# A change to a kernel

A Trainium2 kernel in raw Bass. Each change is traced through the code before it is run; then its result is given, and at the end why.

## The inputs

From the reference program:

~~~python
kernel_name = 'mk_cond_resid_d2_seqx_r4_488e15'
~~~

The reference program's inputs, by name, type and shape:

~~~text
x: float32 [4, 512, 256]
cond_1024: float32 [4, 256]
L0_cond_base_up: float32 [256, 256]
L0_cond_base_down: float32 [256, 256]
L0_cond_ln_gamma: float32 [256]
L0_cond_ln_beta: float32 [256]
L0_cond_W1: float32 [256, 256]
L0_cond_bias1: float32 [256]
L0_cond_W2: float32 [256, 8192]
L0_cond_bias2: float32 [8192]
L1_cond_Wx: float32 [256, 256]
L1_cond_Wh: float32 [256, 256]
L1_cond_b: float32 [256]
~~~

## The kernel

This version passes the check below. Parts that the changes do not touch are left out, as marked.

~~~python
from contextlib import ExitStack
import concourse.bass as bass
from concourse import mybir
F32 = mybir.dt.float32
BF16 = mybir.dt.bfloat16
ALU = mybir.AluOpType
ACT = mybir.ActivationFunctionType
AX = mybir.AxisListType
P = 128
RANK = 8
LN_EPS = 1e-5
TS = 16
PAIR = 2 * TS
NPART = 3
def adaptive_lowrank_then_recurrence(nc, x, cond, base_up, base_down, ln_gamma, ln_beta, W1, bias1, W2,
                                     bias2, Wx, Wh, b_rnn, out):
    B, T, D = x.shape
    K2 = D // P
    NTYPE = 4
    A1, B1, A2, B2 = range(NTYPE)
    Q = B * RANK
    WCOL = D * RANK
    CH = 512
    NCH = WCOL // CH
    NTT = T // P
    NTILE = T // TS
    NPAIR = NTILE // 2
# ... lines 28 to 33 stand in the diff
        def sb(name, shape, dt=F32):
            return ctx.enter_context(nc.sbuf_tensor(name, shape, dt))
        def sem(name):
            return ctx.enter_context(nc.semaphore(name))
        bank = [ctx.enter_context(nc.psum_tensor(f"bank{i}", [P, 512], F32)) for i in range(8)]
        cond_sb = sb("cond_sb", [B, D])
        gamma_sb = sb("gamma_sb", [B, D])
        beta_sb = sb("beta_sb", [B, D])
        w1_sb = sb("w1_sb", [P, K2, D])
        bias1_sb = sb("bias1_sb", [P, K2])
        bias2_sb = sb("bias2_sb", [NTYPE, WCOL])
        w2_sb = sb("w2_sb", [P, K2, NTYPE, WCOL])
        x_sb = sb("x_sb", [P, B, NTT, D])
        up_sb = sb("up_sb", [P, K2, D])
        down_sb = sb("down_sb", [P, K2, D])
        wx_sb = sb("wx_sb", [P, K2, D])
        wh_sb = sb("wh_sb", [P, K2, D])
        b_rows = sb("b_rows", [NPART, D])
        zeros = sb("zeros", [P, P])
        ident = sb("ident", [P, P])
        sel3 = sb("sel3", [P, P // RANK, RANK])
        rmask = sb("rmask", [P, RANK])
        bmask = sb("bmask", [P, B])
        quadrant = sb("quadrant", [NTYPE, NTYPE, Q])
# ... lines 58 to 62 left out
        cn = sb("cn", [B, D])
        eps_sb = sb("eps_sb", [B, 1])
        cT = sb("cT", [P, K2, B])
        gT = sb("gT", [P, K2, B])
# ... lines 67 to 72 stand in the diff
        upT = sb("upT", [P, K2, D])
# ... lines 74 to 80 stand in the diff
        wres = sb("wres", [P, 2, K2, D])
        b_part = sb("b_part", [NPART, 2, D], BF16)
        b_res = sb("b_res", [NPART, 2, D])
        b3 = sb("b3", [NPART, NPART, D])
# ... lines 85 to 92 stand in the diff
        y_sb = sb("y_sb", [P, K2, B, PAIR])
        o_sb = sb("o_sb", [P, D])
        h_hi = h_ring.bitcast(BF16).rearrange("p k s (b w) -> p k s b w", w=2)[:, :, :, :, 1]
        h_start_hi = h_start[:].bitcast(BF16).rearrange("p k (b w) -> p k b w", w=2)[:, :, :, 1]
        r_hi = r_ring[:].bitcast(BF16).rearrange("p k s (b w) -> p k s b w", w=2)[:, :, :, :, 1]
        ld_cond = sem("ld_cond")
# ... lines 99 to 105 stand in the diff
        ld_b = sem("ld_b")
        ld_rnn = sem("ld_rnn")
        const_ready = sem("const_ready")
        pool_step = sem("pool_step")
        dve_step = sem("dve_step")
        quadrant_ready = sem("quadrant_ready")
        var_ready = sem("var_ready")
        std_ready = sem("std_ready")
        cn_ready = sem("cn_ready")
        condT_ready = sem("condT_ready")
# ... lines 116 to 122 stand in the diff
        tr_moved = sem("tr_moved")
# ... lines 124 to 142 stand in the diff
        pad_ready = sem("pad_ready")
        xp1_ready = sem("xp1_ready")
        xr_ready = sem("xr_ready")
        xp2_ready = sem("xp2_ready")
        xp3_ready = sem("xp3_ready")
        h_ready = sem("h_ready")
# ... lines 149 to 151 left out
        y_ready = sem("y_ready")
        yT_ready = sem("yT_ready")
        o_ready = sem("o_ready")
# ... lines 155 to 168 stand in the diff
            return h_start[:, k] if pair == 0 and s == 0 else h_ring[:, k, slot(pair, s - 1)]
# ... lines 170 to 200 stand in the diff
                    sp.dma_start(out[b, bass.ds(done_pair * PAIR, PAIR), :],
                                 o_sb[PAIR * b:PAIR * (b + 1), :]).then_inc(out_done, 16)
            def output(pair, first, last):
                if not first:
                    write_pair(pair - 1)
                if last:
                    write_pair(pair)
            over_pairs(output)
            sp.wait_ge(out_done, 16 * B * NPAIR)
        @block.gpsimd
        def _(pool):
            nc.gpsimd.memset(zeros[:], 0.0).then_inc(pool_step, 1)
            nc.gpsimd.memset(ones[:], 1.0).then_inc(const_ready, 1)
            nc.gpsimd.memset(b3h[:], 0.0).then_inc(pool_step, 1)
            nc.gpsimd.memset(eps_sb[:], LN_EPS).then_inc(const_ready, 1)
            pool.wait_ge(pool_step, 2)
# ... lines 217 to 223 left out
            nc.gpsimd.tensor_copy(quadrant[:], ident[0:NTYPE, 0:NTYPE].unsqueeze(2).broadcast_to(
                [NTYPE, NTYPE, Q])).then_inc(quadrant_ready, 1)
            count = [2]
            def then_wait(ins):
                count[0] += 1
                ins.then_inc(pool_step, 1)
                pool.wait_ge(pool_step, count[0])
            def parts(src, dst):
                then_wait(nc.gpsimd.tensor_copy(dst[0][:], src[:]))
                then_wait(nc.gpsimd.tensor_tensor(wres[:, 0], src[:], dst[0][:], ALU.subtract))
                then_wait(nc.gpsimd.tensor_copy(dst[1][:], wres[:, 0]))
                then_wait(nc.gpsimd.tensor_tensor(wres[:, 1], wres[:, 0], dst[1][:], ALU.subtract))
                return nc.gpsimd.tensor_copy(dst[2][:], wres[:, 1])
            nc.gpsimd.memset(h_start[:, :, B:W], 0.0).then_inc(pad_ready, 1)
            nc.gpsimd.memset(r_ring[:, :, :, B:W], 0.0).then_inc(pad_ready, 1)
            nc.gpsimd.memset(l_ring[:, :, :, B:W], 0.0).then_inc(pad_ready, 1)
            pool.wait_ge(ld_b, 16)
            then_wait(nc.gpsimd.tensor_copy(b_part[:, 0], b_rows[:]))
            then_wait(nc.gpsimd.tensor_tensor(b_res[:, 0], b_rows[:], b_part[:, 0], ALU.subtract))
            then_wait(nc.gpsimd.tensor_copy(b_part[:, 1], b_res[:, 0]))
            then_wait(nc.gpsimd.tensor_tensor(b_res[:, 1], b_res[:, 0], b_part[:, 1], ALU.subtract))
            row = ident[0:NPART, 0:NPART]
            then_wait(nc.gpsimd.tensor_scalar(b3[:, 0], b_part[:, 0], row[:, 0:1], None, ALU.mult))
            then_wait(nc.gpsimd.tensor_scalar(b3[:, 1], b_part[:, 1], row[:, 1:2], None, ALU.mult))
            then_wait(nc.gpsimd.tensor_scalar(b3[:, 2], b_res[:, 1], row[:, 2:3], None, ALU.mult))
            then_wait(nc.gpsimd.tensor_tensor(b3[:, 0], b3[:, 0], b3[:, 1], ALU.add))
            nc.gpsimd.tensor_tensor(b3h[0:NPART], b3[:, 0], b3[:, 2], ALU.add).then_inc(bp_ready, 1)
            pool.wait_ge(ld_rnn, 32)
# ... lines 252 to 302 stand in the diff
            def move_rows(done_pair):
                act.wait_ge(yT_ready, K2 * (done_pair + 1))
# ... lines 305 to 325 stand in the diff
        @block.vector
        def _(dve):
            steps = [0]
            def then_wait(ins):
                steps[0] += 1
                ins.then_inc(dve_step, 1)
                dve.wait_ge(dve_step, steps[0])
            dve.wait_ge(ld_cond, 16)
            then_wait(nc.vector.bn_stats(stats[:], cond_sb[:]))
            nc.vector.bn_aggr(mv[:], stats[:]).then_inc(var_ready, 1)
            dve.wait_ge(std_ready, 1)
            then_wait(nc.vector.reciprocal(rstd[:], std[:]))
            then_wait(nc.vector.tensor_scalar(cn[:], cond_sb[:], mv[:, 0:1], rstd[:], ALU.subtract, ALU.mult))
            dve.wait_ge(ld_gb, 32)
            then_wait(nc.vector.tensor_tensor(cn[:], cn[:], gamma_sb[:], ALU.mult))
            nc.vector.tensor_tensor(cn[:], cn[:], beta_sb[:], ALU.add).then_inc(cn_ready, 1)
            dve.wait_ge(const_ready, 4)
            nc.vector.tensor_reduce(rmask[:], sel3[:].rearrange("p q r -> p r q"), AX.X, ALU.add)
            then_wait(nc.vector.tensor_reduce(bmask[:], sel3[:].rearrange("p (j b) r -> p b j r", b=B), AX.XY,
                                              ALU.add))
            dve.wait_ge(cT_psum, 1)
            nc.vector.tensor_copy(cT[:].rearrange("p k b -> p (k b)"),
                                  bank[7][:, 16:16 + K2 * B]).then_inc(cT_ready, 1)
            dve.wait_ge(g_ready, 2)
            nc.vector.tensor_copy(gRep[:], gT[:].unsqueeze(3).broadcast_to([P, K2, B, RANK])).then_inc(grep_ready, 1)
            DC = CH // RANK
            def keep_rank(h, c):
                rows = slice(Q * min(HALVES[h]), Q * min(HALVES[h]) + 2 * Q)
                dve.wait_ge(w_ready[h], c + 1)
                tmp = wmul[rows, c % 2].rearrange("p (d r) -> p d r", r=RANK)
# ... lines 356 to 394 stand in the diff
                                        ALU.subtract).then_inc(xr_ready, 1)
# ... lines 396 to 402 stand in the diff
            def output_sum(p, col0, in_pair):
                if p == 0 and not (isinstance(in_pair, int) and in_pair == 0):
                    dve.wait_ge(yT_ready, K2 * in_pair)
                for k in range(K2):
                    last = nc.vector.tensor_tensor(
                        y_sb[:, k, :, TS * p:TS * (p + 1)],
# ... lines 409 to 417 stand in the diff
                                                state_hi_before(pair, s, k)[:, 0:B],
                                                ALU.subtract).then_inc(r_ready, 1)
                    for k in range(K2):
                        dve.wait_ge(r_ready, 2 * PAIR * pair + 2 * s + k + 1)
# ... lines 422 to 469 stand in the diff
                    for j in HALVES[h]:
                        last = nc.tensor.matmul(bank[c][Q * j:Q * (j + 1), :],
                                                gRep[:, k].rearrange("p b r -> p (b r)"),
# ... lines 473 to 556 stand in the diff
                if halves[0] == 0 and pairs[0] == (0, 0):
                    nc.tensor.matmul(zb, b3h[:, P * m:P * (m + 1)], ones[:], start=True, stop=False,
                                     skip_group_check=True)
                for k in halves:
                    for w, v in pairs:
                        rhs = xp[v][:, k].rearrange("p (t q b) -> p t q b", q=2, b=B)[:, :, q, :]
                        nc.tensor.matmul(zb, wxp[w][:, k, P * m:P * (m + 1)], rhs, start=False, stop=False,
                                         skip_group_check=True)
            def output_transpose(done_pair, n):
                if n == 0:
                    pe.wait_ge(y_ready, 2 * done_pair + 2)
                    if not (isinstance(done_pair, int) and done_pair == 0):
# ... lines 569 to 577 stand in the diff
                        n = B if stop else W
                        return nc.tensor.matmul(zbank(p, q, m)[:, col0:col0 + n], whp[part][:, k, P * m:P * (m + 1)],
                                                rhs[:, 0:n],
                                                start=False, stop=stop, skip_group_check=True)
                    for k in range(K2):
                        pe.wait_ge(h_ready, done + k + 1)
                        for m in range(K2):
                            for part in range(NPART):
                                product(part, k, m, state_hi_before(pair, s, k))
                    pe.wait_ge(r_ready, done + 1)
# ... lines 588 to 590 left out
                    pe.wait_ge(r_ready, done + 2)
                    for part in range(2):
                        product(part, 1, 0, r_hi[:, 1, q, :])
                    pe.wait_ge(l_ready, done + 1)
                    product(0, 0, 0, l_ring[:, 0, q, :])
                    pe.wait_ge(l_ready, done + 2)
                    product(0, 1, 0, l_ring[:, 1, q, :], stop=True).then_inc(z_ready, 1)
                    for part in range(2):
                        product(part, 1, 1, r_hi[:, 1, q, :])
                    product(0, 0, 1, l_ring[:, 0, q, :])
# ... lines 601 to 614 stand in the diff
            pe.wait_ge(wxp_ready, 1)
            pe.wait_ge(bp_ready, 1)
            for arrived, pairs in ((xp1_ready, PAIRS6[0:3]), (xp2_ready, PAIRS6[3:5]), (xp3_ready, PAIRS6[5:6])):
                pe.wait_ge(arrived, 1)
                for q in range(2):
                    for m in range(K2):
                        input_products(0, q, m, range(K2), pairs)
# ... lines 622 to 642 left out
~~~

## The check

Each version is built for the chip and then run in the instruction-level simulator with its race detector on. The run must end, and the outputs must be finite and agree with the reference within bounds. A version can fail by a data race, a semaphore race, a deadlock, NaN or inf, wrong values, a read of memory that it has not written, or a refusal by the build. The simulator fills memory that was never written with NaN and refuses most reads of bytes that still belong to an earlier tile.

## Change 1, to the kernel above

~~~diff
--- before.py
+++ after.py
@@ -28,6 +28,8 @@
     RING = 2 * PAIR
     TC = TS * B
     W = 52
+    HQ = P // 2
+    WARM = 16
     assert B * PAIR == P
     assert Q == 32 and K2 == 2 and D == 256 and T == 512 and NCH == 4
     with ExitStack() as ctx:
@@ -67,6 +69,8 @@
         gRep = sb("gRep", [P, K2, B, RANK])
         wmul = sb("wmul", [P, 2, CH])
         fac = sb("fac", [P, D])
+        a2T = sb("a2T", [P, K2, Q])
+        b1T = sb("b1T", [P, K2, Q])
         facm = sb("facm", [P, B, D])
         b1m = sb("b1m", [Q, B, D])
         b2s = sb("b2s", [P, D])
@@ -74,7 +78,10 @@
         wd = sb("wd", [P, B, K2, D])
         wu = sb("wu", [P, B, K2, D])
         xT = sb("xT", [P, K2, B, T])
-        midT = x_sb[:].rearrange("p b n d -> p b (n d)").rearrange("p b (k t) -> p b k t", k=K2)
+        u_sb = sb("u_sb", [P, B, P])
+        v_sb = sb("v_sb", [Q, 2, B, HQ])
+        mid0 = sb("mid0", [P, K2, B, P])
+        mid_fill = sb("mid_fill", [P, K2, P])
         x2T = sb("x2T", [P, K2, T * B])
         whp = [sb(f"whp{i}", [P, K2, D], BF16) for i in range(NPART)]
         wxp = [sb(f"wxp{i}", [P, K2, D], BF16) for i in range(NPART)]
@@ -85,8 +92,8 @@
         b3h = sb("b3h", [P, D], BF16)
         xp = [sb(f"xp{i}", [P, K2, TC], BF16) for i in range(NPART)]
         x_res = sb("x_res", [P, K2, TC])
-        h_ring = w2_sb[:, 0].rearrange("p j n -> p (j n)")[:, 0:K2 * RING * W].rearrange(
-            "p (k s w) -> p k s w", k=K2, w=W)
+        h_ring = w2_sb[:, :, A2:].rearrange("p k j n -> p k (j n)")[:, :, 0:RING * W].rearrange(
+            "p k (s w) -> p k s w", w=W)
         h_start = sb("h_start", [P, K2, W])
         r_ring = sb("r_ring", [P, K2, 2, W])
         l_ring = sb("l_ring", [P, K2, 2, W], BF16)
@@ -99,7 +106,7 @@
         ld_gb = sem("ld_gb")
         ld_w1 = sem("ld_w1")
         ld_bias2 = sem("ld_bias2")
-        ld_x = [sem(f"ld_x{b}") for b in range(B)]
+        ld_x = [sem(f"ld_x{n}") for n in range(NTT)]
         ld_down = sem("ld_down")
         ld_up = sem("ld_up")
         ld_w2 = [[[sem(f"ld_w2_{h}_{c}_{k}") for k in range(K2)] for c in range(NCH)] for h in range(2)]
@@ -116,7 +123,6 @@
         cT_psum = sem("cT_psum")
         cT_ready = sem("cT_ready")
         hpre_ready = sem("hpre_ready")
-        h0_ready = sem("h0_ready")
         g_ready = sem("g_ready")
         grep_ready = sem("grep_ready")
         tr_ready = sem("tr_ready")
@@ -124,19 +130,30 @@
         upT_psum = sem("upT_psum")
         upT_ready = sem("upT_ready")
         w_ready = [sem(f"w_ready{h}") for h in range(2)]
-        a2_ready = sem("a2_ready")
-        b1_ready = sem("b1_ready")
-        b2_ready = sem("b2_ready")
-        wd_psum = sem("wd_psum")
-        wd_ready = sem("wd_ready")
-        wu_psum = sem("wu_psum")
-        wu_ready = sem("wu_ready")
+        fac_ready = [sem(f"fac_ready{h}") for h in range(2)]
+        a2T_psum = sem("a2T_psum")
+        a2T_ready = sem("a2T_ready")
+        b1T_psum = sem("b1T_psum")
+        b1T_ready = sem("b1T_ready")
+        u_psum = sem("u_psum")
+        u_ready = sem("u_ready")
+        v_psum = sem("v_psum")
+        v_ready = sem("v_ready")
         mid_psum = sem("mid_psum")
         mid_ready = sem("mid_ready")
         up_psum = sem("up_psum")
-        x2_ready = sem("x2_ready")
         x2_first = sem("x2_first")
         x2_rest = sem("x2_rest")
+        a2m_ready = sem("a2m_ready")
+        b1m_ready = sem("b1m_ready")
+        low_psum = sem("low_psum")
+        low_moved = sem("low_moved")
+        rows_psum = sem("rows_psum")
+        rows_moved = sem("rows_moved")
+        fmid_psum = sem("fmid_psum")
+        fmid_ready = sem("fmid_ready")
+        fup_psum = sem("fup_psum")
+        x2_fill = sem("x2_fill")
         whp_ready = sem("whp_ready")
         wxp_ready = sem("wxp_ready")
         bp_ready = sem("bp_ready")
@@ -155,14 +172,6 @@
         out_done = sem("out_done")
         block = ctx.enter_context(nc.Block())
         HALVES = ((A2, B2), (A1, B1))
-        def tr_bank(g):
-            return bank[4 + g % 2]
-        def low_bank(b):
-            return bank[6 + b % 2]
-        def mid_bank(b, m):
-            return bank[4 + 2 * (b % 2) + m]
-        def up_bank(b, n):
-            return bank[2 * b + n]
         def slot(pair, s):
             return (PAIR * pair + s) % RING
         def state_before(pair, s, k):
@@ -170,31 +179,45 @@
         def state_hi_before(pair, s, k):
             return h_start_hi[:, k] if pair == 0 and s == 0 else h_hi[:, k, slot(pair, s - 1)]
         SUMS, TURN, ROWS, PREFETCH = 3, 4, 5, 8
-        FIRST, PIECES, PIECE0 = 64, 2, 3
+        LOW, UNIT, ROWS_STEP = 1, 3, 12
+        NUNIT = B * (NTT - 1)
+        REST = {2: 2, 4: 5, 6: 6}
+        def unit_of(tile):
+            return 1 + (tile - UNIT) // B, (tile - UNIT) % B
+        def is_unit(tile):
+            return UNIT <= tile < UNIT + NUNIT
         def zbank(p, q, m):
             return bank[4 * p + 2 * q + m]
+        def low_out(tile, s):
+            return bank[4 * (1 - tile % 2) + 1 + s % 3][:, P:P + D]
+        def fmid_out(tile, m):
+            return bank[4 * (1 - tile % 2) + 1 + m][:, P:2 * P]
+        def fup_out(tile, n):
+            return bank[4 * (1 - tile % 2) + 3 - 2 * n][:, P:2 * P]
+        def rows_out(tile):
+            return bank[4 * (1 - tile % 2) + 1][:, 2 * P:4 * P]
         def over_pairs(body):
             for pair in range(NPAIR):
                 body(pair, pair == 0, pair == NPAIR - 1)
         @block.sync
         def _(sp):
             w2v = W2.rearrange("(k p) (j n) -> k p j n", p=P, j=NTYPE)
-            def load_x(b):
-                sp.dma_start(x_sb[:, b], x[b].rearrange("(n p) d -> p n d", p=P)).then_inc(ld_x[b], 16)
+            def load_x(n):
+                sp.dma_start(x_sb[:, :, n], x[:, P * n:P * (n + 1)].rearrange("b p d -> p b d")).then_inc(ld_x[n], 16)
             def load_w2(h):
                 j = min(HALVES[h])
                 for c in range(NCH):
                     for k in range(K2):
                         sp.dma_start(w2_sb[:, k, j:j + 2, CH * c:CH * (c + 1)],
                                      w2v[k, :, j:j + 2, CH * c:CH * (c + 1)]).then_inc(ld_w2[h][c][k], 16)
+            load_x(0)
+            sp.dma_start(down_sb[:], base_down.rearrange("(k p) n -> p k n", p=P)).then_inc(ld_down, 16)
             load_w2(0)
-            load_x(1)
-            sp.dma_start(down_sb[:], base_down.rearrange("(k p) n -> p k n", p=P)).then_inc(ld_down, 16)
-            load_x(2)
-            load_x(3)
-            load_w2(1)
             sp.dma_start(wx_sb[:], Wx.rearrange("(k p) n -> p k n", p=P)).then_inc(ld_rnn, 16)
             sp.dma_start(wh_sb[:], Wh.rearrange("(k p) n -> p k n", p=P)).then_inc(ld_rnn, 16)
+            load_w2(1)
+            for n in range(1, NTT):
+                load_x(n)
             def write_pair(done_pair):
                 sp.wait_ge(o_ready, done_pair + 1)
                 for b in range(B):
@@ -252,51 +275,49 @@
             parts(wx_sb, wxp).then_inc(wxp_ready, 1)
             pool.wait_ge(wxp_ready, 1)
             parts(wh_sb, whp).then_inc(whp_ready, 1)
-            for h in range(2):
-                pool.wait_ge(w_ready[h], NCH)
+            pool.wait_ge(w_ready[0], NCH)
             nc.gpsimd.memset(h_ring[:, :, :, B:W], 0.0).then_inc(pad_ready, 1)
         @block.scalar
         def _(act):
             act.dma_start(cond_sb[:], cond).then_inc(ld_cond, 16)
+            act.dma_start(bias2_sb[:], bias2.rearrange("(j n) -> j n", j=NTYPE)).then_inc(ld_bias2, 16)
+            act.dma_start(w1_sb[:], W1.rearrange("(k p) n -> p k n", p=P)).then_inc(ld_w1, 16)
             act.dma_start(gamma_sb[:], ln_gamma.partition_broadcast(B)).then_inc(ld_gb, 16)
             act.dma_start(beta_sb[:], ln_beta.partition_broadcast(B)).then_inc(ld_gb, 16)
-            act.dma_start(bias2_sb[:], bias2.rearrange("(j n) -> j n", j=NTYPE)).then_inc(ld_bias2, 16)
-            act.dma_start(w1_sb[:], W1.rearrange("(k p) n -> p k n", p=P)).then_inc(ld_w1, 16)
             act.dma_start(bias1_sb[:], bias1.rearrange("(k p) -> p k", p=P),
                           allow_slow_non_contiguous=True).then_inc(ld_w1, 16)
-            act.dma_start(b_rows[:], b_rnn.partition_broadcast(NPART)).then_inc(ld_b, 16)
-            act.dma_start(x_sb[:, 0], x[0].rearrange("(n p) d -> p n d", p=P)).then_inc(ld_x[0], 16)
-            act.dma_start(up_sb[:], base_up.rearrange("(k p) n -> p k n", p=P)).then_inc(ld_up, 16)
             act.wait_ge(const_ready, 4)
             act.wait_ge(var_ready, 1)
             nc.scalar.activation(std[:], mv[:, 1:2], ACT.Sqrt, bias=eps_sb[:]).then_inc(std_ready, 1)
+            act.dma_start(up_sb[:], base_up.rearrange("(k p) n -> p k n", p=P)).then_inc(ld_up, 16)
+            act.dma_start(b_rows[:], b_rnn.partition_broadcast(NPART)).then_inc(ld_b, 16)
             act.wait_ge(condT_ready, 1)
             for m in range(K2):
                 nc.scalar.copy(h_start[:, m, 0:B], bank[7][:, B * m:B * (m + 1)]).then_inc(h_ready, 1)
-            def move_transposes(g):
-                act.wait_ge(tr_ready, g + 1)
-                nc.scalar.copy(xT[:, g % K2, g // K2, :], tr_bank(g)[:]).then_inc(tr_moved, 1)
+            for k in range(K2):
+                act.wait_ge(tr_ready, k + 1)
+                nc.scalar.copy(xT[:, k, :, 0:P], bank[6 - k][:].rearrange("p (b t) -> p b t", b=B)).then_inc(
+                    tr_moved, 1)
             act.wait_ge(hpre_ready, 1)
             act.wait_ge(ld_w1, 32)
             for m in range(K2):
                 nc.scalar.activation(gT[:, m, :], bank[7][:, 32 + B * m:32 + B * (m + 1)], ACT.Gelu,
                                      bias=bias1_sb[:, m:m + 1]).then_inc(g_ready, 1)
-            move_transposes(0)
-            move_transposes(1)
             act.wait_ge(upT_psum, 1)
             nc.scalar.copy(upT[:].rearrange("p k n -> p (k n)"), bank[6][:]).then_inc(upT_ready, 1)
-            for g in range(K2, B * K2):
-                move_transposes(g)
-            for b in range(B):
-                for m in range(K2):
-                    act.wait_ge(mid_psum, K2 * b + m + 1)
-                    nc.scalar.activation(midT[:, b, m, :], mid_bank(b, m)[:], ACT.Gelu).then_inc(mid_ready, 1)
+            act.wait_ge(a2T_psum, 1)
+            nc.scalar.copy(a2T[:].rearrange("p k q -> p (k q)"), bank[7][:, 64:64 + K2 * Q]).then_inc(a2T_ready, 1)
+            for m in range(K2):
+                act.wait_ge(mid_psum, m + 1)
+                nc.scalar.activation(mid0[:, m].rearrange("p b t -> p (b t)"), bank[4 + m][:], ACT.Gelu).then_inc(
+                    mid_ready, 1)
+            act.wait_ge(b1T_psum, 1)
+            nc.scalar.copy(b1T[:].rearrange("p k q -> p (k q)"), bank[7][:, 128:128 + K2 * Q]).then_inc(b1T_ready, 1)
             def x_part1(col0):
                 nc.scalar.copy(xp[0][:], x2T[:, :, bass.ds(col0, TC)]).then_inc(xp1_ready, 1)
             def x_part2(tile_no):
                 act.wait_ge(xr_ready, tile_no + 1)
                 nc.scalar.copy(xp[1][:], x_res[:]).then_inc(xp2_ready, 1)
-            act.wait_ge(x2_ready, K2 * (B - 1))
             act.wait_ge(x2_first, K2)
             x_part1(0)
             x_part2(0)
@@ -305,21 +326,38 @@
                 if not (isinstance(done_pair, int) and done_pair == 0):
                     act.wait_ge(out_done, 16 * B * done_pair)
                 nc.scalar.copy(o_sb[:], zbank(1, 0, 0)[:, D:2 * D]).then_inc(o_ready, 1)
+            def fill_mid(tile, m):
+                act.wait_ge(fmid_psum, K2 * (tile - UNIT) + m + 1)
+                nc.scalar.activation(mid_fill[:, m], fmid_out(tile, m), ACT.Gelu).then_inc(fmid_ready, 1)
+            def fill_rows(tile):
+                n, b = unit_of(tile + 1)
+                act.wait_ge(rows_psum, tile + 1 - UNIT + 1)
+                nc.scalar.copy(xT[:, :, b, P * n:P * (n + 1)],
+                               rows_out(tile).rearrange("p (k t) -> p k t", k=K2)).then_inc(rows_moved, 1)
             def states(pair, first, last):
                 for s in range(PAIR):
+                    tile, i = 2 * pair + s // TS, s % TS
                     for m in range(K2):
                         act.wait_ge(z_ready, 2 * PAIR * pair + 2 * s + m + 1)
                         zt = zbank(s // TS, s % 2, m)[:, B * (s % TS // 2):B * (s % TS // 2 + 1)]
                         nc.scalar.activation(h_ring[:, m, slot(pair, s), 0:B], zt, ACT.Tanh).then_inc(h_ready, 1)
                     if not (last and s >= TS):
-                        if s % TS == 0:
-                            if 2 * pair + s // TS > 2:
-                                act.wait_ge(y_ready, 2 * pair + s // TS - 2)
+                        if i == 0:
+                            if tile + 1 in REST:
+                                act.wait_ge(x2_rest, REST[tile + 1])
+                            if (tile + 1) % (P // TS) == 0:
+                                act.wait_ge(x2_fill, B * K2 * ((tile + 1) // (P // TS)))
+                            if tile > 2:
+                                act.wait_ge(y_ready, tile - 2)
                             x_part1((PAIR * pair + TS * (s // TS + 1)) * B)
-                        if s % TS == 1:
-                            x_part2(2 * pair + s // TS + 1)
+                        if i == 1:
+                            x_part2(tile + 1)
                     if s == ROWS and not first:
                         move_rows(pair - 1)
+                    if is_unit(tile) and i in (2, 3):
+                        fill_mid(tile, i - 2)
+                    if is_unit(tile + 1) and i == ROWS_STEP:
+                        fill_rows(tile)
                 if last:
                     move_rows(pair)
             over_pairs(states)
@@ -356,39 +394,31 @@
                 then_wait(nc.vector.tensor_tensor(
                     tmp, bank[c][rows, :].rearrange("p (d r) -> p d r", r=RANK),
                     rmask[rows].unsqueeze(1).broadcast_to([2 * Q, DC, RANK]), ALU.mult))
-                then_wait(nc.vector.tensor_reduce(fac[rows, DC * c:DC * (c + 1)], tmp, AX.X, ALU.add))
+                nc.vector.tensor_reduce(fac[rows, DC * c:DC * (c + 1)], tmp, AX.X, ALU.add).then_inc(fac_ready[h], 1)
+                dve.wait_ge(fac_ready[h], c + 1)
             for c in range(NCH):
                 keep_rank(0, c)
-            nc.vector.tensor_copy(b2s[Q * A2:Q * (A2 + 1)], fac[Q * B2:Q * (B2 + 1)]).then_inc(b2_ready, 1)
-            for b in range(B):
-                nc.vector.tensor_scalar(facm[Q * A2:Q * (A2 + 1), b], fac[Q * A2:Q * (A2 + 1)],
-                                        bmask[Q * A2:Q * (A2 + 1), b:b + 1], None, ALU.mult).then_inc(a2_ready, 1)
-            dve.wait_ge(ld_down, 16)
-            for b in range(B):
-                dve.wait_ge(wd_psum, b + 1)
-                nc.vector.tensor_tensor(wd[:, b].rearrange("p k n -> p (k n)"), low_bank(b)[:],
-                                        down_sb[:].rearrange("p k n -> p (k n)"), ALU.add).then_inc(wd_ready, 1)
-            for c in range(NCH):
+            keep_rank(1, 0)
+            dve.wait_ge(u_psum, 1)
+            rows = slice(Q * B2, Q * (B2 + 1))
+            nc.vector.tensor_tensor(u_sb[rows], bank[6][rows, :].rearrange("p (b t) -> p b t", b=B),
+                                    bmask[rows].unsqueeze(2).broadcast_to([Q, B, P]), ALU.mult).then_inc(u_ready, 1)
+            for c in range(1, NCH):
                 keep_rank(1, c)
-            for b in range(B):
-                nc.vector.tensor_scalar(b1m[:, b], fac[Q * B1:Q * (B1 + 1)], bmask[Q * B1:Q * (B1 + 1), b:b + 1],
-                                        None, ALU.mult).then_inc(b1_ready, 1)
-            dve.wait_ge(upT_ready, 1)
-            for b in range(B):
-                dve.wait_ge(wu_psum, b + 1)
-                nc.vector.tensor_tensor(wu[:, b].rearrange("p k n -> p (k n)"), bank[b][:],
-                                        upT[:].rearrange("p k n -> p (k n)"), ALU.add).then_inc(wu_ready, 1)
-            def make_x2(b, n, t0, t1):
+            def mask_v(h):
+                dve.wait_ge(v_psum, h + 1)
+                nc.vector.tensor_tensor(v_sb[:, h],
+                                        bank[6][0:Q, B * HQ * h:B * HQ * (h + 1)].rearrange("p (b t) -> p b t", b=B),
+                                        bmask[0:Q].unsqueeze(2).broadcast_to([Q, B, HQ]), ALU.mult).then_inc(
+                                            v_ready, 1)
+            def make_x2(n, t0, t1):
                 return nc.vector.scalar_tensor_tensor(
-                    out=x2T[:, n].rearrange("p (t b) -> p b t", b=B)[:, b, t0:t1], in0=xT[:, n, b, t0:t1], scalar=2.0,
-                    in1=up_bank(b, n)[:, t0:t1], op0=ALU.mult, op1=ALU.add)
-            for b in range(B):
-                for n in range(K2):
-                    dve.wait_ge(up_psum, K2 * b + n + 1)
-                    if b < B - 1:
-                        make_x2(b, n, 0, T).then_inc(x2_ready, 1)
-                    else:
-                        make_x2(b, n, 0, FIRST).then_inc(x2_first, 1)
+                    out=x2T[:, n].rearrange("p (t b) -> p b t", b=B)[:, :, t0:t1], in0=xT[:, n, :, t0:t1], scalar=2.0,
+                    in1=bank[4 + n][:].rearrange("p (b t) -> p b t", b=B)[:, :, t0:t1], op0=ALU.mult, op1=ALU.add)
+            mask_v(0)
+            for n in range(K2):
+                dve.wait_ge(up_psum, n + 1)
+                make_x2(n, 0, PAIR).then_inc(x2_first, 1)
             def x_res1(tile_no, col0):
                 dve.wait_ge(xp1_ready, tile_no + 1)
                 nc.vector.tensor_tensor(x_res[:], x2T[:, :, bass.ds(col0, TC)], xp[0][:],
@@ -396,7 +426,6 @@
             def x_part3(tile_no):
                 dve.wait_ge(xp2_ready, tile_no + 1)
                 nc.vector.tensor_tensor(xp[2][:], x_res[:], xp[1][:], ALU.subtract).then_inc(xp3_ready, 1)
-            dve.wait_ge(x2_ready, K2 * (B - 1))
             dve.wait_ge(x2_first, K2)
             x_res1(0, 0)
             x_part3(0)
@@ -409,9 +438,42 @@
                         x2T[:, k, bass.ds(col0, TC)].rearrange("p (t b) -> p b t", b=B),
                         h_ring[:, k, slot(in_pair, TS * p):slot(in_pair, TS * p) + TS, 0:B].rearrange("p t b -> p b t"), ALU.add)
                 last.then_inc(y_ready, 1)
+            def rest_of_first_quarter(i):
+                if i in (0, 3):
+                    make_x2(i // 3, PAIR, 2 * PAIR).then_inc(x2_rest, 1)
+                if i == 4:
+                    mask_v(1)
+                if 5 <= i < 9:
+                    n, quarter = (i - 5) // 2, 2 + (i - 5) % 2
+                    dve.wait_ge(up_psum, K2 + n + 1)
+                    make_x2(n, PAIR * quarter, PAIR * (quarter + 1)).then_inc(x2_rest, 1)
+                if i == 11:
+                    nc.vector.tensor_copy(b2s[Q * A2:Q * (A2 + 1)], fac[Q * B2:Q * (B2 + 1)]).then_inc(a2m_ready, 1)
+                if i >= 12:
+                    b = i - 12
+                    nc.vector.tensor_scalar(facm[Q * A2:Q * (A2 + 1), b], fac[Q * A2:Q * (A2 + 1)],
+                                            bmask[Q * A2:Q * (A2 + 1), b:b + 1], None, ALU.mult).then_inc(a2m_ready, 1)
+            def move_low(which, i):
+                j = i - 3
+                dve.wait_ge(low_psum, B * K2 * which + j + 1)
+                b, k = j // K2, j % K2
+                dst, base = (wd, down_sb) if which == 0 else (wu, upT)
+                nc.vector.tensor_tensor(dst[:, b, k], low_out(LOW + which, j), base[:, k], ALU.add).then_inc(
+                    low_moved, 1)
+            def mask_b1(b):
+                nc.vector.tensor_scalar(b1m[:, b], fac[Q * B1:Q * (B1 + 1)], bmask[Q * B1:Q * (B1 + 1), b:b + 1],
+                                        None, ALU.mult).then_inc(b1m_ready, 1)
+            def fill_x2(tile, n):
+                t, b = unit_of(tile)
+                dve.wait_ge(fup_psum, K2 * (tile - UNIT) + n + 1)
+                nc.vector.scalar_tensor_tensor(
+                    out=x2T[:, n].rearrange("p (t b) -> p b t", b=B)[:, b, P * t:P * (t + 1)],
+                    in0=xT[:, n, b, P * t:P * (t + 1)], scalar=2.0, in1=fup_out(tile, n), op0=ALU.mult,
+                    op1=ALU.add).then_inc(x2_fill, 1)
             def residues(pair, first, last):
                 for s in range(PAIR):
                     q = s % 2
+                    tile, i = 2 * pair + s // TS, s % TS
                     for k in range(K2):
                         dve.wait_ge(h_ready, 2 * PAIR * pair + 2 * s + k + 1)
                         nc.vector.tensor_tensor(r_ring[:, k, q, 0:B], state_before(pair, s, k)[:, 0:B],
@@ -422,48 +484,52 @@
                         nc.vector.tensor_tensor(l_ring[:, k, q, 0:B], r_ring[:, k, q, 0:B], r_hi[:, k, q, 0:B],
                                                 ALU.subtract).then_inc(l_ready, 1)
                     if not (last and s >= TS):
-                        if s % TS == 1:
-                            x_res1(2 * pair + s // TS + 1, (PAIR * pair + TS * (s // TS + 1)) * B)
-                        if s % TS == 2:
-                            x_part3(2 * pair + s // TS + 1)
-                    if first and PIECE0 <= s < PIECE0 + PIECES * K2:
-                        n, i = (s - PIECE0) % K2, (s - PIECE0) // K2
-                        make_x2(B - 1, n, FIRST + (T - FIRST) // PIECES * i,
-                                FIRST + (T - FIRST) // PIECES * (i + 1)).then_inc(x2_rest, 1)
+                        if i == 1:
+                            x_res1(tile + 1, (PAIR * pair + TS * (s // TS + 1)) * B)
+                        if i == 2:
+                            x_part3(tile + 1)
                     if s == SUMS and not first:
                         output_sum(1, (PAIR * pair - TS) * B, pair - 1)
                     if s == TS + SUMS:
                         output_sum(0, PAIR * pair * B, pair)
+                    if tile == 0:
+                        rest_of_first_quarter(i)
+                    if tile in (LOW, LOW + 1) and 3 <= i < 11:
+                        move_low(tile - LOW, i)
+                    if tile == LOW and 11 <= i < 15:
+                        mask_b1(i - 11)
+                    if is_unit(tile) and i in (6, 8):
+                        fill_x2(tile, (i - 6) // 2)
                 if last:
                     dve.wait_ge(h_ready, 2 * PAIR * (pair + 1) + 2)
                     output_sum(1, (PAIR * pair + TS) * B, pair)
             over_pairs(residues)
         @block.tensor
         def _(pe):
+            zeros_h = zeros[:].bitcast(BF16)
+            pe.wait_ge(pool_step, 1)
+            for _ in range(WARM):
+                nc.tensor.matmul(bank[0][:, 0:D], zeros_h[:, 0:P], zeros_h[:, 0:D], start=True, stop=True)
             pe.wait_ge(const_ready, 4)
             pe.wait_ge(ld_cond, 16)
             for k in range(K2):
                 last = nc.tensor.transpose(bank[7][:, B * k:B * (k + 1)], cond_sb[:, P * k:P * (k + 1)],
                                            ident[0:B, 0:B])
             last.then_inc(condT_ready, 1)
-            pe.wait_ge(ld_bias2, 16)
-            pe.wait_ge(quadrant_ready, 1)
-            for c in range(NCH):
+            def bias_product(c):
                 nc.tensor.matmul(bank[c][:], quadrant[:].rearrange("j i q -> j (i q)"),
                                  bias2_sb[:, CH * c:CH * (c + 1)], start=True, stop=False, skip_group_check=True)
-            pe.wait_ge(cn_ready, 1)
-            pe.wait_ge(h_ready, 2)
-            for k in range(K2):
-                last = nc.tensor.transpose(bank[7][:, 16 + B * k:16 + B * (k + 1)], cn[:, P * k:P * (k + 1)],
-                                           ident[0:B, 0:B])
-            last.then_inc(cT_psum, 1)
-            pe.wait_ge(ld_w1, 32)
-            pe.wait_ge(cT_ready, 1)
-            for m in range(K2):
-                for k in range(K2):
-                    last = nc.tensor.matmul(bank[7][:, 32 + B * m:32 + B * (m + 1)], w1_sb[:, k, P * m:P * (m + 1)],
-                                            cT[:, k, :], start=(k == 0), stop=(k == K2 - 1))
-            last.then_inc(hpre_ready, 1)
+            def columns(ps, b=B):
+                return ps.rearrange("p (b t) -> p b t", b=b)
+            def first_transposes(k):
+                for b in range(B):
+                    last = nc.tensor.transpose(bank[6 - k][:, P * b:P * (b + 1)], x_sb[:, b, 0, P * k:P * (k + 1)],
+                                               ident[:])
+                last.then_inc(tr_ready, 1)
+            def base_down_product(m, k):
+                pe.wait_ge(tr_moved, k + 1)
+                nc.tensor.matmul(columns(bank[4 + m][:]), down_sb[:, k, P * m:P * (m + 1)], xT[:, k, :, 0:P],
+                                 start=(k == 0), stop=False, skip_group_check=True)
             def w_products(h, c):
                 for k in range(K2):
                     pe.wait_ge(ld_w2[h][c][k], 16)
@@ -473,84 +539,90 @@
                                                 w2_sb[:, k, j, CH * c:CH * (c + 1)], start=False,
                                                 stop=(k == K2 - 1), skip_group_check=True)
                 last.then_inc(w_ready[h], 1)
-            def transposes(g):
-                if g % K2 == 0:
-                    pe.wait_ge(ld_x[g // K2], 16)
-                if g >= 2:
-                    pe.wait_ge(tr_moved, g - 1)
-                for i in range(NTT):
-                    last = nc.tensor.transpose(tr_bank(g)[:, P * i:P * (i + 1)],
-                                               x_sb[:, g // K2, i, P * (g % K2):P * (g % K2 + 1)], ident[:])
-                last.then_inc(tr_ready, 1)
-            def up_transposes():
-                pe.wait_ge(ld_up, 16)
-                for i in range(K2 * K2):
-                    last = nc.tensor.transpose(bank[6][:, P * i:P * (i + 1)],
-                                               up_sb[:, i % K2, P * (i // K2):P * (i // K2 + 1)], ident[:])
-                last.then_inc(upT_psum, 1)
-            def low_down(b):
-                pe.wait_ge(a2_ready, b + 1)
-                if b >= 2:
-                    pe.wait_ge(wd_ready, b - 1)
+            def factor_transposes(j, h, col0, done):
                 for k in range(K2):
-                    last = nc.tensor.matmul(low_bank(b)[:, D * k:D * (k + 1)],
-                                            facm[Q * A2:Q * (A2 + 1), b, P * k:P * (k + 1)],
-                                            b2s[Q * A2:Q * (A2 + 1), :], start=True, stop=True)
-                last.then_inc(wd_psum, 1)
-            def low_up(b):
-                pe.wait_ge(b1_ready, b + 1)
+                    pe.wait_ge(fac_ready[h], NCH // K2 * (k + 1))
+                    last = nc.tensor.transpose(bank[7][:, col0 + Q * k:col0 + Q * (k + 1)],
+                                               fac[Q * j:Q * (j + 1), P * k:P * (k + 1)],
+                                               ident[Q * j:Q * (j + 1), Q * j:Q * (j + 1)])
+                last.then_inc(done, 1)
+            def base_up_product(n, k):
+                nc.tensor.matmul(bank[4 + n][:], upT[:, k, P * n:P * (n + 1)],
+                                 mid0[:, k].rearrange("p b t -> p (b t)"), start=(k == 0), stop=False,
+                                 skip_group_check=True)
+            def v_product(h, k):
+                last = nc.tensor.matmul(columns(bank[6][0:Q, B * HQ * h:B * HQ * (h + 1)]), b1T[:, k],
+                                        mid0[:, k, :, HQ * h:HQ * (h + 1)], start=(k == 0), stop=(k == K2 - 1))
+                if k == K2 - 1:
+                    last.then_inc(v_psum, 1)
+            def a1_product(h, n):
+                pe.wait_ge(v_ready, h + 1)
+                nc.tensor.matmul(columns(bank[4 + n][:])[:, :, HQ * h:HQ * (h + 1)], fac[Q * A1:Q * (A1 + 1), P * n:P * (n + 1)],
+                                 v_sb[:, h], start=False, stop=(h == 1), skip_group_check=True).then_inc(up_psum, 1)
+            pe.wait_ge(ld_x[0], 16)
+            first_transposes(0)
+            first_transposes(1)
+            pe.wait_ge(ld_bias2, 16)
+            pe.wait_ge(quadrant_ready, 1)
+            bias_product(0)
+            pe.wait_ge(cn_ready, 1)
+            pe.wait_ge(h_ready, 2)
+            for k in range(K2):
+                last = nc.tensor.transpose(bank[7][:, 16 + B * k:16 + B * (k + 1)], cn[:, P * k:P * (k + 1)],
+                                           ident[0:B, 0:B])
+            last.then_inc(cT_psum, 1)
+            pe.wait_ge(ld_down, 16)
+            base_down_product(0, 0)
+            pe.wait_ge(ld_w1, 32)
+            pe.wait_ge(cT_ready, 1)
+            for m in range(K2):
                 for k in range(K2):
-                    last = nc.tensor.matmul(bank[b][:, D * k:D * (k + 1)], b1m[:, b, P * k:P * (k + 1)],
-                                            fac[Q * A1:Q * (A1 + 1), :], start=True, stop=True)
-                last.then_inc(wu_psum, 1)
-            def down(b):
-                pe.wait_ge(wd_ready, B if b else 1)
-                if b >= 2:
-                    pe.wait_ge(mid_ready, K2 * (b - 1))
-                for m in range(K2):
-                    for k in range(K2):
-                        last = nc.tensor.matmul(mid_bank(b, m)[:], wd[:, b, k, P * m:P * (m + 1)],
-                                                xT[:, k, b, :], start=(k == 0), stop=(k == K2 - 1))
-                    last.then_inc(mid_psum, 1)
-            def up(b):
-                pe.wait_ge(wu_ready, 2 if b == 0 else B)
-                pe.wait_ge(mid_ready, K2 * (b + 1))
-                for n in range(K2):
-                    for k in range(K2):
-                        last = nc.tensor.matmul(up_bank(b, n)[:], wu[:, b, k, P * n:P * (n + 1)],
-                                                midT[:, b, k, :], start=(k == 0), stop=(k == K2 - 1))
-                    last.then_inc(up_psum, 1)
+                    last = nc.tensor.matmul(bank[7][:, 32 + B * m:32 + B * (m + 1)], w1_sb[:, k, P * m:P * (m + 1)],
+                                            cT[:, k, :], start=(k == 0), stop=(k == K2 - 1))
+            last.then_inc(hpre_ready, 1)
+            bias_product(1)
+            base_down_product(0, 1)
+            bias_product(2)
             pe.wait_ge(grep_ready, 1)
             w_products(0, 0)
-            transposes(0)
+            base_down_product(1, 0)
             w_products(0, 1)
-            transposes(1)
+            bias_product(3)
+            base_down_product(1, 1)
             w_products(0, 2)
-            up_transposes()
+            pe.wait_ge(ld_up, 16)
+            for i in range(K2 * K2):
+                last = nc.tensor.transpose(bank[6][:, P * i:P * (i + 1)],
+                                           up_sb[:, i % K2, P * (i // K2):P * (i // K2 + 1)], ident[:])
+            last.then_inc(upT_psum, 1)
             w_products(0, 3)
-            for g in range(K2, 3 * K2):
-                transposes(g)
-            pe.wait_ge(b2_ready, 1)
+            w_products(1, 0)
+            factor_transposes(A2, 0, 64, a2T_psum)
             pe.wait_ge(upT_ready, 1)
-            low_down(0)
-            low_down(1)
-            transposes(6)
-            transposes(7)
-            low_down(2)
-            low_down(3)
-            pe.wait_ge(tr_moved, B * K2)
-            down(0)
-            w_products(1, 0)
-            down(1)
+            pe.wait_ge(a2T_ready, 1)
+            for k in range(K2):
+                last = nc.tensor.matmul(columns(bank[6][Q * B2:Q * (B2 + 1), :]), a2T[:, k], xT[:, k, :, 0:P],
+                                        start=(k == 0), stop=(k == K2 - 1))
+            last.then_inc(u_psum, 1)
             w_products(1, 1)
+            pe.wait_ge(u_ready, 1)
+            for m in range(K2):
+                nc.tensor.matmul(columns(bank[4 + m][:]), fac[Q * B2:Q * (B2 + 1), P * m:P * (m + 1)],
+                                 u_sb[Q * B2:Q * (B2 + 1)], start=False, stop=True, skip_group_check=True).then_inc(
+                                     mid_psum, 1)
             w_products(1, 2)
+            pe.wait_ge(mid_ready, K2)
+            for k in range(K2):
+                base_up_product(0, k)
             w_products(1, 3)
-            down(2)
-            for b in range(B):
-                low_up(b)
-            down(3)
-            for b in range(B):
-                up(b)
+            for k in range(K2):
+                base_up_product(1, k)
+            factor_transposes(B1, 1, 128, b1T_psum)
+            pe.wait_ge(b1T_ready, 1)
+            for k in range(K2):
+                v_product(0, k)
+            for n in range(K2):
+                a1_product(0, n)
             PAIRS6 = [(0, 0), (1, 0), (2, 0), (0, 1), (1, 1), (0, 2)]
             def input_products(p, q, m, halves, pairs=PAIRS6):
                 zb = zbank(p, q, m)[:, 0:TC // 2]
@@ -569,9 +641,56 @@
                         pe.wait_ge(o_ready, done_pair)
                 nc.tensor.transpose(zbank(1, 0, 0)[:, D + P * n:D + P * (n + 1)],
                                     y_sb[:, n].rearrange("p b t -> p (b t)"), ident[:]).then_inc(yT_ready, 1)
+            def rest_of_first_quarter(i):
+                if i in (0, 1):
+                    v_product(1, i)
+                if i in (4, 5):
+                    a1_product(1, i - 4)
+            def low_product(which, i):
+                b, k = i // K2, i % K2
+                if which == 0:
+                    pe.wait_ge(a2m_ready, b + 2)
+                    left, right = facm[Q * A2:Q * (A2 + 1), b], b2s[Q * A2:Q * (A2 + 1), :]
+                else:
+                    pe.wait_ge(b1m_ready, b + 1)
+                    left, right = b1m[:, b], fac[Q * A1:Q * (A1 + 1), :]
+                if i >= 3:
+                    pe.wait_ge(low_moved, B * K2 * which + i - 2)
+                nc.tensor.matmul(low_out(LOW + which, i), left[:, P * k:P * (k + 1)], right, start=True,
+                                 stop=True).then_inc(low_psum, 1)
+            def unit_product(tile, i):
+                t, b = unit_of(tile)
+                u, n, k = tile - UNIT, i // 2 % K2, i % K2
+                if i == 0:
+                    pe.wait_ge(rows_moved, u + 1)
+                if i == 2 and u > 0:
+                    pe.wait_ge(x2_fill, K2 * u)
+                if i == 4:
+                    pe.wait_ge(fmid_ready, K2 * (u + 1))
+                if i < 4:
+                    ins = nc.tensor.matmul(fmid_out(tile, n), wd[:, b, k, P * n:P * (n + 1)],
+                                           xT[:, k, b, P * t:P * (t + 1)], start=(k == 0), stop=(k == K2 - 1))
+                    if k == K2 - 1:
+                        ins.then_inc(fmid_psum, 1)
+                else:
+                    ins = nc.tensor.matmul(fup_out(tile, n), wu[:, b, k, P * n:P * (n + 1)], mid_fill[:, k],
+                                           start=(k == 0), stop=(k == K2 - 1))
+                    if k == K2 - 1:
+                        ins.then_inc(fup_psum, 1)
+            def turn_rows(tile):
+                n, b = unit_of(tile + 1)
+                if b == 0:
+                    pe.wait_ge(ld_x[n], 16)
+                if tile + 1 == UNIT:
+                    pe.wait_ge(low_moved, 2 * B * K2)
+                for k in range(K2):
+                    last = nc.tensor.transpose(rows_out(tile)[:, P * k:P * (k + 1)], x_sb[:, b, n, P * k:P * (k + 1)],
+                                               ident[:])
+                last.then_inc(rows_psum, 1)
             def recurrence(pair, first, last):
                 for s in range(PAIR):
                     p, q = s // TS, s % 2
+                    tile, i = 2 * pair + p, s % TS
                     col0 = B * (s % TS // 2)
                     done = 2 * PAIR * pair + 2 * s
                     def product(part, k, m, rhs, stop=False):
@@ -601,14 +720,26 @@
                     product(0, 1, 1, l_ring[:, 1, q, :], stop=True).then_inc(z_ready, 1)
                     if TURN <= s < TURN + K2 and not first:
                         output_transpose(pair - 1, s - TURN)
-                    i = s % TS - PREFETCH
-                    if i >= 0 and not (last and p == 1):
-                        if i == 0:
-                            pe.wait_ge(xp2_ready, 2 * pair + p + 2)
-                            pe.wait_ge(xp3_ready, 2 * pair + p + 2)
+                    if tile == 0:
+                        rest_of_first_quarter(i)
+                    if tile in (LOW, LOW + 1) and i < PREFETCH:
+                        low_product(tile - LOW, i)
+                    if is_unit(tile) and i < PREFETCH:
+                        unit_product(tile, i)
+                    if is_unit(tile + 1) and i == ROWS_STEP:
+                        turn_rows(tile)
+                    if i >= PREFETCH and not (last and p == 1):
+                        if i == PREFETCH:
+                            pe.wait_ge(xp3_ready, tile + 2)
                             if p == 0 and not first:
                                 pe.wait_ge(o_ready, pair)
-                        input_products(1 - p, i // 4, i // 2 % 2, [i % 2])
+                            if tile == 0:
+                                pe.wait_ge(x2_rest, 4)
+                        e = i - PREFETCH
+                        if i < ROWS_STEP or i > ROWS_STEP + 1:
+                            input_products(1 - p, e // 4, e // 2 % 2, [e % 2])
+                        if i == ROWS_STEP + 1:
+                            input_products(1 - p, 1, 0, range(K2))
                 if last:
                     for n in range(K2):
                         output_transpose(pair, n)
~~~

### Trace

1. Hunks in order.
- Constants HQ=64, WARM=16; new SBUF a2T, b1T, u_sb, v_sb, mid0, mid_fill; midT (alias of x_sb) goes.
- h_ring moves to the A2/B2 half of w2_sb, per k.
- ld_x becomes per time block n; semaphores added and removed.
- Bank helpers go; LOW=1, UNIT=3, ROWS_STEP=12, REST, low_out, fmid_out, fup_out, rows_out arrive (banks 4*(1-tile%2)+1..3).
- sync and act queues reorder loads; Pool pads h_ring after w_ready[0] alone.
- ACT moves first transposes, a2T, b1T, mid0; in the loop fill_mid, fill_rows.
- DVE: fac_ready, u/v masks, make_x2 in pieces, move_low, mask_b1, fill_x2.
- PE: warm-up, new front, in-loop low_product, unit_product, turn_rows, shifted prefetch.

2. Space. The new tensors take 256+256+2048+2048+4096+1024 = 9728 bytes per partition. The printed tensors (w2_sb 65536, x_sb, xT and x2T 16384 each, and so on) come to about 205,050 with them. The Trainium skill's SBUF page gives about 208 KiB = 212,992 usable. Lines 58 to 62 are left out; nearly 8 KB remains for them.

3. h_ring. RING*W = 64*52 = 3328 columns, and the A2/B2 slice has 2*2048 = 4096 per k. Could w2 still be read there? HALVES[0] is (A2, B2), and `pool.wait_ge(w_ready[0], NCH)` follows all h=0 products. load_w2(1) writes j 0:2, which is disjoint. ACT tanh writes come after z_ready from PE, later in PE order than those products. Closed.

4. Warm-up. `pe.wait_ge(pool_step, 1)`: zeros is the first pool_step increment, b3h's memset the second, on one engine. Each core runs its share of instruction N before N+1, so zeros completes first. zeros as BF16 is [128, 256], legal; bank 0 is restarted by bias_product(0). Closed.

5. Front, banks 4 to 7. first_transposes fill banks 6 and 5. base_down_product(1,0) overwrites bank 5 and waits only for tr_moved 1, but base_down_product(0,1) earlier on PE waited for 2. up_transposes use bank 6 after that. The u product takes bank 6 rows 96:128 after upT_ready. Bank 7 columns 64.. come after grep_ready, hence after the gT reads; b1T columns come after a2T_ready. Operand partitions: fac[64:96] with ident[64:96, 64:96], and fac[96:128] with u_sb[96:128], match.

6. w_products(1,0) writes bank 0 rows 0:64 while keep_rank(0,0) may still read rows 64:128. Is that a collision? The Trainium skill's PSUM page states that different quadrants of one bank ran clean. Later chunks come after fac_ready[0] reaches 4 in factor_transposes. The granularity of the race detector is not printed; a small risk remains.

7. Tile 0. DVE at i=0 and 3 reads banks 4 and 5 (t 32:64); PE a1_product(1,n) at i=4,5 writes the same banks. PE waits `v_ready` 2, raised by mask_v(1) at DVE i=4, after both reads. DVE i=5..8 takes quarters 2 and 3, with x2_rest reaching 6. PE input products at i=8 go to bank 4 after x2_rest 4, which covers both n=0 pieces. Bank 5 starts at i=10, after r_ready of step 10, which DVE issues after its step 8. REST: tile 2 needs 2, tile 4 needs 5 (n=1, quarter 2 at i=7), tile 6 needs 6. Right.

8. Low products. Tile 1, i=0..7, banks 1,2,3 in turn; i=3 reuses bank 1 and waits low_moved 1, from DVE step 3. The last moves are j=6 (bank 1) at i=9 and j=7 (bank 2) at i=10. Input products reach bank 1 at i=10 and bank 2 at i=13, each after r_ready of its own step. a2m_ready b+2 = one copy plus b+1 masks. Tile 2 uses banks 5 to 7 after h_ready 66, so all tanh reads of tile 1 are over. Closed.

9. Units. Tiles 3 to 14, x2_fill two each: 8 after tile 6, asked by ACT at tile 7; 16 after tile 10, asked at 15; 24 after tile 14, asked at 23. fmid is issued at i=0..3, ACT gelus at i=2,3, PE waits fmid_ready at 4; fup at 4..7, DVE reads at 6 and 8. No cycle. Bank 1 of the other group is read by DVE at i=8 and restarted at i=10. Closed.

10. turn_rows. It runs at i=12 for tiles 2 to 13 and transposes into `bank[4 * (1 - tile % 2) + 1][:, 2 * P:4 * P]`. Who else has this bank? Prefetch is `input_products(1 - p, e // 4, e // 2 % 2, [e % 2])`: at i=10, e=2 gives q=0, m=1, zbank(1-p,0,1) = bank 4*(1-p)+1, the same bank. At i=10 its b3h product has start=True on columns 0:32; i=10 and 11 complete the input sums there. For tile 2 this is bank 5.

11. Does a transpose to columns 256:512 disturb columns 0:32? The data stay. The PSUM page states that a first_mm write clears the written bits over the whole 2 KiB bank in the quadrants it writes, here all four, and that a later matmul without first_mm overwrites where the bit is clear. turn_rows gives no start argument, and the builder's flag is not printed; a transpose is a complete one-shot result, and one that accumulated would add to old bank contents, so a start flag is the plain reading. The second transpose sets bits only in its own columns, leaving 0:32 clear.

12. Is the bit restored before use? From i=13 the input products go to (q1,m0) and (q1,m1), banks 6 and 7 for tile 2; none returns to bank 5. At tile 3, i=0, `product(part, k, m, ...)` with m=1 writes zbank(1,0,1)[:, 0:52] with start=False. The bits on 0:32 are clear, so it overwrites all 32 columns: the current four get only the state product, the other 28 get the zero pad. The bias and x·Wx sums for half m=1 at the even steps of tile 3 (t=48, 50, ..., 62) are lost. Tanh then takes finite wrong arguments.

13. Does output_transpose have the same trouble? It writes bank 4 at s=4,5, before bank 4's start at i=8, so no open sum is hit. unit_product and low_product also finish before i=8. Only turn_rows falls between a group's start and its last accumulation.

14. Is the access ordered otherwise? ACT's fill_rows at i=12 reads bank 5 columns 256:512; PE next writes that bank in tile 3 after h_ready of step 15, later in ACT order. No race there, so the run goes on to the end.

15. Ranking. The cleared bits at turn_rows occur on every schedule, from tile 2 through 13, and lose whole input terms. The quadrant-level overlap in step 6 is only a possible complaint. The forecast is a finished run with finite, wrong outputs.

Verdict before the run: it gives wrong values (chance of passing: 13 in 100).

### Result

The version passed the check.

## Why change 1 passed

A near version failed with a data race:

~~~text
PsumBankConflict: PSUM bank conflict (core 0): PE WRITE(bank3) and the earlier DVE READ(bank3) both use PSUM bank 3, partitions 0-31, and nothing orders them: the earlier instruction is DVE instruction #299 and engine PE is only synchronized with DVE instructions through #298.
[cut]
~~~

From that version to this one:

~~~diff
--- before.py
+++ after.py
@@ -194,5 +194,5 @@
             return bank[4 * (1 - tile % 2) + 1 + m][:, P:2 * P]
         def fup_out(tile, n):
-            return bank[4 * (1 - tile % 2) + 3][:, P * (1 + n):P * (2 + n)]
+            return bank[4 * (1 - tile % 2) + 3 - 2 * n][:, P:2 * P]
         def rows_out(tile):
             return bank[4 * (1 - tile % 2) + 1][:, 2 * P:4 * P]
~~~

The place most likely to break is `fup_out`. In a unit tile PE issues the n=0 products at i=4 and 5 and the n=1 products at i=6 and 7. DVE reads n=0 at i=6 in `fill_x2`, after that step's `l_ready` subtractions. PE's `unit_product` at i=6 follows only the wait on those subtractions, so nothing orders it after the read.

In the near version both n lie in `bank[4 * (1 - tile % 2) + 3]`, in different columns. Its message fits: PE is synchronized through DVE #298. Counted over the printed DVE instructions, #298 is the last `l_ready` subtraction of i=6 in tile 3, and #299 is `fill_x2` with n=0. Bank 3 means an odd tile. The rule, from the message and the PSUM page, is that a bank in the same partitions counts, not the columns.

Here `+ 3 - 2 * n` puts n=1 in bank 1 or 5. ACT's read of fmid there is closed by `pe.wait_ge(fmid_ready, K2 * (u + 1))` at i=4. DVE's n=1 read at i=8 precedes the bank's next PE write at i=10, behind that step's `r_ready`.

The outputs agreed within bounds; whether the open sum under `turn_rows` survived in the simulator is not shown by that. Whether an fp32 transpose clears written bits on a chip: not run.

The trace in hindsight. The forecast of wrong outputs in step 15 failed; it took its ranking from steps 11 and 12. Step 11 took the transpose to be a bank-clearing start because one that accumulated "would add to old bank contents". That elimination fails: the bias matmul with `start=True` at i=10 had already cleared the whole bank's bits, so a transpose without the flag into columns 256:512 would overwrite and leave 0:32 set. The page's statement that a transpose clears the bits covers 1- and 2-byte elements, while these are fp32. The passing result refutes the forecast of outputs out of bounds, but does not by itself refute the predicted loss; which mechanism the builder uses is not shown.

Step 9 noted "fup at 4..7, DVE reads at 6 and 8" and placed the i=8 read in bank 1, but did not say whether the i=6 write and the i=6 read share a bank. `fup_out` gives banks 3 and 1 for an odd tile, 7 and 5 for an even one; that was the line to quote. The lost-sum fault named is not seen in the passing run.

To carry over. When PE work is slotted between recurrence steps, compare each PSUM write with the other engine's read at the same step by bank and quadrant, not by column. Before calling a sum lost to a transpose, test both values of its start flag against the bits that the preceding start left.
